# Phase A edge pipeline: K/V/Q products, transposes and copies handled two columns at a time, with the scan lag raised to match

A Trainium2 kernel in raw Bass, reviewed for correctness before it was run.

## The reference

~~~python
import numpy as np
import jax
import jax.numpy as jnp
def _softmax(x, axis=-1):
    return jax.nn.softmax(x, axis=axis)
def _gelu(x):
    return jax.nn.gelu(x, approximate=True)
def _silu(x):
    return jax.nn.silu(x)
def _sigmoid(x):
    return jax.nn.sigmoid(x)
def _layernorm(x, axis=-1, eps=1e-05):
    m = jnp.mean(x, axis=axis, keepdims=True)
    v = jnp.var(x, axis=axis, keepdims=True)
    return (x - m) / jnp.sqrt(v + eps)
def _scatter_add(tgt, idx, src, axis=0):
    return tgt.at[idx].add(src)
def _segment_sum(src, seg, n):
    return jax.ops.segment_sum(src, seg, n)
kernel_name = 'mk_gnn_resnorm_d2_gnn_r64_bcba51'
def setup_inputs(seed: int=0):
    np.random.seed(seed)
    _w = jnp.asarray
    def _rec_inputs():
        import jax
        import jax.numpy as jnp
        _gk = jax.random.key(seed)
        x = -0.000202 + 1 * jax.random.normal(jax.random.fold_in(_gk, 1), (100000, 128), jnp.float32)
        src = jax.random.randint(jax.random.fold_in(_gk, 2), (25000,), 0, 100000, jnp.int32)
        dst = jax.random.randint(jax.random.fold_in(_gk, 3), (25000,), 0, 100000, jnp.int32)
        _o = jnp.argsort(dst, stable=True)
        src = src[_o]
        dst = dst[_o]
        edge_attr_50 = jax.random.uniform(jax.random.fold_in(_gk, 13), (25000, 50), jnp.float32, 0.0, 1)
        edge_weight = jax.random.uniform(jax.random.fold_in(_gk, 15), (25000,), jnp.float32, 0.0, 0.999998)
        return (x, src, dst, edge_attr_50, edge_weight)
    x, src, dst, edge_attr_50, edge_weight = _rec_inputs()
    def _L0_gnn_setup():
        import jax, jax.numpy as jnp
        import numpy as np
        N = 50000
        E = 12500
        D_NODE = 128
        D_MSG = 64
        R = 50
        H = 4
        C = D_MSG // H
        def _segment_softmax(alpha, seg, num_segments):
            amax = jax.ops.segment_max(alpha, seg, num_segments=num_segments)
            amax = jnp.where(jnp.isfinite(amax), amax, 0.0)
            ex = jnp.exp(alpha - amax[seg])
            den = jax.ops.segment_sum(ex, seg, num_segments=num_segments)
            return ex / den[seg]
        key = jax.random.key(seed)
        ks = jax.random.split(key, 16)
        s = 0.05
        inp = {'x': jax.random.normal(ks[0], (N, D_NODE), dtype=jnp.float32), 'edge_attr': jax.random.uniform(ks[1], (E, R), dtype=jnp.float32), 'edge_index': jax.random.randint(ks[2], (2, E), 0, N, dtype=jnp.int64), 'batch': jnp.zeros((N,), dtype=jnp.int64), 'W_n2m': jax.random.normal(ks[3], (D_NODE, D_MSG), dtype=jnp.float32) * s, 'W_edge': jax.random.normal(ks[4], (R, D_MSG), dtype=jnp.float32) * s, 'W_q': jax.random.normal(ks[5], (D_MSG, D_MSG), dtype=jnp.float32) * s, 'b_q': jnp.zeros((D_MSG,), dtype=jnp.float32), 'W_k': jax.random.normal(ks[6], (D_MSG, D_MSG), dtype=jnp.float32) * s, 'b_k': jnp.zeros((D_MSG,), dtype=jnp.float32), 'W_v': jax.random.normal(ks[7], (D_MSG, D_MSG), dtype=jnp.float32) * s, 'b_v': jnp.zeros((D_MSG,), dtype=jnp.float32), 'W_e': jax.random.normal(ks[8], (D_MSG, D_MSG), dtype=jnp.float32) * s, 'W_skip': jax.random.normal(ks[9], (D_MSG, D_MSG), dtype=jnp.float32) * s, 'b_skip': jnp.zeros((D_MSG,), dtype=jnp.float32), 'W_beta': jax.random.normal(ks[10], (3 * D_MSG, 1), dtype=jnp.float32) * s, 'W_m2n': jax.random.normal(ks[11], (D_MSG, D_NODE), dtype=jnp.float32) * s}
        return inp
    _L0_gnn_all = _L0_gnn_setup()
    _L0_gnn_in = {k: v for k, v in _L0_gnn_all.items() if k in ('W_n2m', 'W_edge', 'W_q', 'b_q', 'W_k', 'b_k', 'W_v', 'b_v', 'W_e', 'W_skip', 'b_skip', 'W_beta', 'W_m2n')}
    del _L0_gnn_all
    def _L1_gnn_setup():
        import jax, jax.numpy as jnp
        import numpy as np
        N_NODES = 50000
        N_EDGES = 10000
        D_IN = 128
        D_HID = 128
        key = jax.random.key(seed)
        ks = jax.random.split(key, 7)
        X = jax.random.normal(ks[0], (N_NODES, D_IN), dtype=jnp.float32)
        w1 = jax.random.normal(ks[1], (D_IN, D_HID), dtype=jnp.float32) * 0.05
        w2 = jax.random.normal(ks[2], (D_IN, D_HID), dtype=jnp.float32) * 0.05
        b = jax.random.normal(ks[3], (D_HID,), dtype=jnp.float32) * 0.05
        edge_weight = jax.random.uniform(ks[4], (N_EDGES,), dtype=jnp.float32)
        edge_src = jax.random.randint(ks[5], (N_EDGES,), 0, N_NODES, dtype=jnp.int32)
        edge_dst = jax.random.randint(ks[6], (N_EDGES,), 0, N_NODES, dtype=jnp.int32)
        return {'X': X, 'w1': w1, 'w2': w2, 'b': b, 'edge_weight': edge_weight, 'edge_src': edge_src, 'edge_dst': edge_dst}
    _L1_gnn_all = _L1_gnn_setup()
    _L1_gnn_in = {k: v for k, v in _L1_gnn_all.items() if k in ('w1', 'w2', 'b')}
    del _L1_gnn_all
    return {'x': x, 'src': src, 'dst': dst, 'edge_attr_50': edge_attr_50, 'edge_weight': edge_weight, 'L0_gnn_W_n2m': _L0_gnn_in['W_n2m'], 'L0_gnn_W_edge': _L0_gnn_in['W_edge'], 'L0_gnn_W_q': _L0_gnn_in['W_q'], 'L0_gnn_b_q': _L0_gnn_in['b_q'], 'L0_gnn_W_k': _L0_gnn_in['W_k'], 'L0_gnn_b_k': _L0_gnn_in['b_k'], 'L0_gnn_W_v': _L0_gnn_in['W_v'], 'L0_gnn_b_v': _L0_gnn_in['b_v'], 'L0_gnn_W_e': _L0_gnn_in['W_e'], 'L0_gnn_W_skip': _L0_gnn_in['W_skip'], 'L0_gnn_b_skip': _L0_gnn_in['b_skip'], 'L0_gnn_W_beta': _L0_gnn_in['W_beta'], 'L0_gnn_W_m2n': _L0_gnn_in['W_m2n'], 'L1_gnn_w1': _L1_gnn_in['w1'], 'L1_gnn_w2': _L1_gnn_in['w2'], 'L1_gnn_b': _L1_gnn_in['b']}
def reference(x, src, dst, edge_attr_50, edge_weight, L0_gnn_W_n2m, L0_gnn_W_edge, L0_gnn_W_q, L0_gnn_b_q, L0_gnn_W_k, L0_gnn_b_k, L0_gnn_W_v, L0_gnn_b_v, L0_gnn_W_e, L0_gnn_W_skip, L0_gnn_b_skip, L0_gnn_W_beta, L0_gnn_W_m2n, L1_gnn_w1, L1_gnn_w2, L1_gnn_b):
    import jax
    import jax.numpy as jnp
    def _L0_gnn_ref(x, edge_attr, edge_index, batch, W_n2m, W_edge, W_q, b_q, W_k, b_k, W_v, b_v, W_e, W_skip, b_skip, W_beta, W_m2n):
        import jax, jax.numpy as jnp
        import numpy as np
        N = 50000
        E = 12500
        D_NODE = 128
        D_MSG = 64
        R = 50
        H = 4
        C = D_MSG // H
        def _segment_softmax(alpha, seg, num_segments):
            amax = jax.ops.segment_max(alpha, seg, num_segments=num_segments)
            amax = jnp.where(jnp.isfinite(amax), amax, 0.0)
            ex = jnp.exp(alpha - amax[seg])
            den = jax.ops.segment_sum(ex, seg, num_segments=num_segments)
            return ex / den[seg]
        src, dst = (edge_index[0], edge_index[1])
        n = x.shape[0]
        xm = x @ W_n2m
        e = edge_attr @ W_edge
        q = (xm @ W_q + b_q).reshape(n, H, C)
        k = (xm @ W_k + b_k).reshape(n, H, C)
        v = (xm @ W_v + b_v).reshape(n, H, C)
        ee = (e @ W_e).reshape(-1, H, C)
        k_e = k[src] + ee
        alpha = jnp.sum(q[dst] * k_e, axis=-1) / jnp.sqrt(jnp.float32(C))
        alpha = _segment_softmax(alpha, dst, n)
        msg = (v[src] + ee) * alpha[..., None]
        out = jax.ops.segment_sum(msg, dst, num_segments=n).reshape(n, H * C)
        x_r = xm @ W_skip + b_skip
        beta = jax.nn.sigmoid(jnp.concatenate([out, x_r, out - x_r], axis=-1) @ W_beta)
        out = beta * x_r + (1.0 - beta) * out
        return out @ W_m2n
    def _L1_gnn_ref(X, w1, w2, b, edge_weight, edge_src, edge_dst):
        import jax, jax.numpy as jnp
        import numpy as np
        N_NODES = 50000
        N_EDGES = 10000
        D_IN = 128
        D_HID = 128
        X0 = jnp.einsum('ab,bc->ac', X, w1)
        X1 = jnp.einsum('ab,bc->ac', X, w2)
        msgs = X1[edge_src] * edge_weight[:, None]
        agg = jax.ops.segment_sum(msgs, edge_dst, num_segments=X.shape[0])
        return jax.nn.relu(X0 + agg + b)
    edge_index = jnp.stack([src, dst])
    batch0 = jnp.zeros((100000,), jnp.int32)
    x = _layernorm(x + _L0_gnn_ref(x, edge_attr_50, edge_index, batch0, L0_gnn_W_n2m, L0_gnn_W_edge, L0_gnn_W_q, L0_gnn_b_q, L0_gnn_W_k, L0_gnn_b_k, L0_gnn_W_v, L0_gnn_b_v, L0_gnn_W_e, L0_gnn_W_skip, L0_gnn_b_skip, L0_gnn_W_beta, L0_gnn_W_m2n), axis=-1)
    x = _layernorm(x + _L1_gnn_ref(x, L1_gnn_w1, L1_gnn_w2, L1_gnn_b, edge_weight, src, dst), axis=-1)
    return x
_drawn_inputs = setup_inputs
def setup_inputs(seed=0):
    import zlib
    import numpy as np
    out = dict(_drawn_inputs(seed))
    spreads = {'L0_gnn_b_q': (0.0, 0.8),
     'L0_gnn_b_k': (0.0, 2.0),
     'L0_gnn_b_v': (0.0, 2.0),
     'L0_gnn_b_skip': (0.0, 0.409)}
    factors = {'edge_attr_50': 8.0,
     'L0_gnn_W_edge': 8.0,
     'L0_gnn_W_q': 8.0,
     'L0_gnn_W_k': 28.834,
     'L0_gnn_W_v': 9.287,
     'L0_gnn_W_e': 7.247,
     'L0_gnn_W_beta': 8.0}
    for name, (base, spread) in spreads.items():
        noise = np.random.default_rng([zlib.crc32(name.encode()), seed]).standard_normal(out[name].shape)
        drawn = base * np.exp(spread * noise) if base else spread * noise
        out[name] = jnp.asarray(drawn.astype(out[name].dtype))
    for name, factor in factors.items():
        out[name] = (out[name] * factor).astype(out[name].dtype)
    return out
~~~

## The kernel before

This version passed the check below.

Parts that the change does not touch are left out, as marked.

~~~python
from contextlib import ExitStack
import concourse.bass as bass
from concourse import mybir
F32 = mybir.dt.float32
BF16 = mybir.dt.bfloat16
I32 = mybir.dt.int32
ALU = mybir.AluOpType
ACT = mybir.ActivationFunctionType
AX_X = mybir.AxisListType.X
P = 128
D = 128
DM = 64
R = 50
H = 4
C = DM // H
NJ = 4
GN = NJ * P
U = 4
EPS = 1e-5
TOP = 88.0
FAR = 1e38
LEAD = 60.0
NZ = 3
NP = 1
QSCALE = 1.0 / C ** 0.5
def wait(eng, sem, value):
    if not (isinstance(value, int) and value <= 0):
        eng.wait_ge(sem, value)
def live(k, lag, n):
    return not isinstance(k, int) or 0 <= k - lag < n
def back(k, u, it, lag):
    return k - lag, (u - lag) % U, it + (u - lag) // U
def uses(n, slot):
    return -(-(n - slot) // U)
def run_steps(eng, n, lag, step):
    first, whole = max(1, -(-lag // U)), (n - 1) // U
    for k in range(first * U):
        step(k, k % U, k // U)
    with eng.Fori(first, whole) as it:
        for u in range(U):
            step(it * U + u, u, it)
    for k in range(whole * U, n + lag):
        step(k, k % U, k // U)
def all_steps(n, lag, step):
    for k in range(n + lag):
        step(k, k % U, k // U)
def gnn_kernel(nc, x, xT, src, dst, ea, eaT, ew, w_n2mT, w_edgeT, w_q, b_q, w_k, b_k, w_v, b_v,
               w_e, w_skip, b_skip, w_beta, w_m2n, w_1, w_2, b_1, out):
    N = x.shape[0]
    E = src.shape[1]
    T = -(-E // (P * U)) * U
    EP = P * T
    G = -(-N // (GN * U)) * U
    assert G == T and G * GN - N < GN and EP - E < T
    VLAST = T - (EP - E)
# ... lines 56 to 58 left out
    GC = G1 + 8
    E1 = 8
    UV = 12
    TC = T // 4
    SCANS = H + H * C
    h_tab = nc.dram_tensor("h_tab", (N, D), F32, kind="Internal").ap()
    h_two = nc.dram_tensor("h_two", (GC * GN, D), F32, kind="Internal").ap()
    hd_scr = nc.dram_tensor("hd_scr", (T2, P, 2 * D), F32, kind="Internal").ap()
    dst_tab = nc.dram_tensor("dst_s", (EP + 2, 1), I32, kind="Internal").ap()
    ea_s = nc.dram_tensor("ea_s", (EP, R), F32, kind="Internal").ap()
    ea_t = ea_s.rearrange("(p t) r -> p t r", p=P)
    eaT_s = nc.dram_tensor("eaT_s", (T2, R, 2 * P), F32, kind="Internal").ap()
    src_tab = nc.dram_tensor("src_s", (E, 1), I32, kind="Internal").ap()
    ew_tab = nc.dram_tensor("ew_s", (E, 1), F32, kind="Internal").ap()
    dst_s, src_s, ew_s = (tab.rearrange("n a -> a n") for tab in (dst_tab, src_tab, ew_tab))
    with ExitStack() as ctx:
        def sb(name, shape, dt=F32):
            return ctx.enter_context(nc.sbuf_tensor(name, shape, dt))
        def sem(name):
            return ctx.enter_context(nc.semaphore(name))
        pt = ctx.enter_context(nc.psum_tensor("pt", [P, 2, 512], F32))
        pk = ctx.enter_context(nc.psum_tensor("pk", [P, 2, 512], F32))
        pd = ctx.enter_context(nc.psum_tensor("pd", [P, 2, NJ, 256], F32))
# ... lines 82 to 173 left out
        CH = EP // 8
# ... lines 175 to 191 left out
        S = {n: sem(n) for n in (
# ... lines 193 to 207 left out
        UG = U + 2
        GL = U
# ... lines 210 to 218 left out
        def store_group(eng, tab, st, j, ju):
            if isinstance(j, int) and j == G - 1:
                for q in range(U):
                    eng.wait_ge(ring[st][q], last - (16 if q == ju else 0))
            eng.dma_start(rows_of(tab, j), hout[ju]).then_inc(ring[st][ju], 16)
        val_row = val[:, :, :, :].rearrange("p h c t -> p (h c t)")
# ... lines 225 to 238 left out
        def _(sp):
# ... lines 240 to 253 left out
            sp.dma_start(ew_t[P - 1:P, 0:VLAST], ew[0:1, (P - 1) * T:E]).then_inc(S["edge_in"], 16)
            sp.wait_ge(S["drops"], 1)
            sp.dma_start(drop_row, drop_p).then_inc(S["drop_in"], 16)
            sp.wait_ge(S["rows"], 1)
            for i in range(3):
                sp.dma_start(bias3[i:i + 1, :], brow_b[0:1, i, :]).then_inc(S["rows_in"], 16)
            sp.wait_ge(S["r_o"], 1)
            sp.dma_start(r_o[DM:P, 1, :], r_o[0:DM, 0, :]).then_inc(S["rows_in"], 16)
            sp.wait_ge(S["ea_cp"], 16)
            sp.wait_ge(S["ordered"], 1)
            def step_a(k, u, it):
                j = k - 2
                if j >= 0 and j % 2 == 0:
                    if j == 2 * E1:
                        sp.wait_ge(S["ea_cp2"], 16)
                    wait(sp, S["kv_a"], j - 2)
                    sp.dma_start(pair[0:R, j // 2 % 2, :], eaT_s[j // 2, :, :]).then_inc(ring["ea_in"][j // 2 % 2], 16)
                if live(k, 0, T):
                    wait(sp, S["pre_d1"], k - U + 1)
                    sp.dma_start(xg[:, u, :], rows_of(x, k)).then_inc(ring["xg_in"][u], 16)
                    wait(sp, S["mm_d1"], k - U + 1)
                    sp.dma_start(xgT[:, u, :], xT[k, :, :]).then_inc(ring["xgT_in"][u], 16)
            all_steps(T, 2, step_a)
            for q in range(U):
                sp.wait_ge(ring["h_st"][q], last)
            def load_h(g):
                if U <= g < G1:
                    sp.wait_ge(S["u_d2"], g - U + 1)
                elif g >= G1 + UV:
                    sp.wait_ge(S["u_d2"], g - UV + 1)
                if g == G1:
                    sp.wait_ge(S["os_b1"], T2)
                if g == GC:
                    for q in range(U):
                        sp.wait_ge(ring["h_sc"][q], 32 * uses(T2, q))
                sp.dma_start(h_rows(g), rows_of(h_two if g < GC else h_tab, g)).then_inc(h_sem(g), 16)
            for g in range(GC):
                sp.dma_start(rows_of(h_two, g), rows_of(h_tab, g)).then_inc(S["h_cp"], 16)
# ... lines 292 to 306 left out
            for q in range(U):
                sp.wait_ge(ring["hd_st"][q], 16 * uses(T2, q))
            for q in range(T4):
                u = q % U
# ... lines 311 to 319 left out
        def _(gp):
            gp.memset(ident[:, :], 0.0).then_inc(S["id0"], 1)
            gp.wait_ge(S["id0"], 1)
            gp.affine_select(out=ident[:, :], in_=ident[:, :], compare_op=ALU.not_equal, fill=1.0, base=0,
# ... lines 324 to 326 left out
            with gp.If(unsorted > 0):
# ... lines 328 to 332 left out
                gp.iota(eidx.bitcast(I32), [[1, T]], base=0, channel_multiplier=T).then_inc(S["g_iota"], 1)
                gp.memset(ea_in[:, 0, :], 0.0).then_inc(S["g_one"], 1)
                gp.wait_ge(S["g_one"], 1)
                gp.wait_ge(S["ranked"], 1)
                top_edge, top_place = gp.to_reg(E - 1), gp.to_reg(E)
                def send(t, last_row, seen):
                    col = lambda a: a[:, bass.ds(t, 1)]
                    gp.dma_start(ea_in[0:P - 1, 0, :], ea[0:(P - 1) * T, :].rearrange("(p t) r -> p t r", t=T)
                                 [:, bass.ds(t, 1), :].rearrange("p a r -> p (a r)")).then_inc(S["g_ea"], 16)
                    if last_row:
                        gp.dma_start(ea_in[P - 1:P, 0, :], ea[bass.ds(t + (P - 1) * T, 1), :]).then_inc(S["g_ea"], 16)
                    gp.tensor_copy(idx2[:, 0, 0:1], col(rank_i)).then_inc(S["g_one"], 1)
                    gp.tensor_copy(idx2[:, 0, 1:2], col(rank1_i)).then_inc(S["g_one"], 1)
# ... lines 346 to 348 left out
                    gp.wait_ge(S["g_one"], 1 + 5 * (t + 1))
                    gp.wait_ge(S["g_ea"], seen + (32 if last_row else 16))
                    gp.sem_inc(S["issued"], 1)
                    for tab, one, i, top in ((src_tab[:, :], one_src.bitcast(I32), 0, top_edge),
# ... lines 353 to 372 left out
                with gp.Fori(0, T2) as q:
                    for i in range(2):
# ... lines 375 to 377 left out
                        gp.dma_start(eaT_s[bass.ds(q, 1), :, i * P:(i + 1) * P].rearrange("a r p -> p (a r)"),
                                     ea_in[:, 0, :], allow_slow_non_contiguous=True).then_inc(S["g_turn"], 16)
                        gp.wait_ge(S["g_turn"], q * 64 + (32 * i + 32))
                gp.wait_ge(S["g_back"], 7 * 16)
# ... lines 382 to 384 left out
            for k in range(T):
                u = k % U
                if k >= U:
                    gp.wait_ge(S["t_a"], k - U + 1)
                gp.indirect_dma_start(out=ring_a[:, u, :], out_offset=None, in_=x[:, :],
                                      in_offset=bass.IndirectOffsetOnAxis(ap=gidx[:, k, 0:1], axis=0))\
# ... lines 391 to 397 left out
            for k in range(T2):
# ... lines 399 to 401 left out
                for i in range(2):
                    gp.indirect_dma_start(out=h_tab[:, :],
                                          out_offset=bass.IndirectOffsetOnAxis(ap=sidx[:, 2 * k + i:2 * k + i + 1], axis=0),
                                          in_=hd2[u][:, i * D:(i + 1) * D], in_offset=None, bounds_check=top_row,
                                          oob_is_err=False).then_inc(ring["h_sc"][u], 16)
            for q in range(U):
                gp.wait_ge(ring["h_sc"][q], 32 * uses(T2, q))
            gp.wait_ge(S["t_a"], T)
            gp.wait_ge(S["mm_b1"], T2)
            for q in range(U):
                gp.wait_ge(ring["hd_st"][q], 16 * uses(T2, q))
            for k in range(T + GL):
                if k < T:
# ... lines 415 to 420 left out
                if j >= 0:
                    gp.wait_ge(hs_in[j % UG], 16 * (j // UG + 1))
                    gp.tensor_tensor(agg[:, j, :], agg[:, j, :], ew_t[:, j:j + 1].to_broadcast([P, D]),
                                     ALU.mult).then_inc(S["agg_b2"], 1)
            for q in range(U):
                gp.wait_ge(ring["z_st"][q], last)
            for k in range(T):
# ... lines 428 to 430 left out
                gp.indirect_dma_start(out=out[:, :],
                                      out_offset=bass.IndirectOffsetOnAxis(ap=sidx[:, k:k + 1], axis=0),
                                      in_=hout[q % U][:, i * D:(i + 1) * D], in_offset=None, bounds_check=top_row,
                                      oob_is_err=False).then_inc(ring["z_sc"][q % U], 16)
        @block.tensor
        def _(pe):
            pe.wait_ge(S["w_in"], 16 * 16)
            pe.matmul(pk[:, 0, 0:3 * DM], n2mT, kvq_w, start=True, stop=True).then_inc(S["wprod"], 1)
            pe.matmul(pk[0:R, 1, 0:DM], edgeT, e_w, start=True, stop=True).then_inc(S["wprod"], 1)
            pe.matmul(pt[0:DM, 0, 0:P], skip_w, n2mT, start=True, stop=True).then_inc(S["wprod"], 1)
            pe.wait_ge(S["wcopy"], 2)
            pe.matmul(pt[:, 1, 0:D + 1], wnsT, r_c[:, :], start=True, stop=True).then_inc(S["wprod"], 1)
            pe.matmul(pd[0:1, 0, 0, 0:D + 1], bskip, r_c[:, :], start=True, stop=True).then_inc(S["wprod"], 1)
            pe.wait_ge(S["wcopy"], 5)
            pe.wait_ge(S["rows_in"], 4 * 16)
            pe.wait_ge(S["id1"], 1)
            for k in range(T + 2):
                if k > 1:
                    j = k - 2
                    pe.wait_ge(S["xsT_a"], j + 1)
                    pe.wait_ge(ring["ea_in"][j // 2 % 2], 16 * (j // 4 + 1))
                    if j > 1:
                        pe.wait_ge(S["v_a"], j - 1)
                        pe.wait_ge(S["pr_a"], j - 1)
                    pe.matmul(pk[:, j % 2, 0:3 * DM], pair[:, j // 2 % 2, j % 2 * P:(j % 2 + 1) * P], b_kvq[:, :],
                              start=True, stop=False)
                    pe.matmul(pk[:, j % 2, 0:2 * DM], xT_two[:, j + 2, :], a_kv[:, :], start=False, stop=False)
                    pe.matmul(pk[:, j % 2, 2 * DM:3 * DM], xT_two[:, j, :], a_q[:, :], start=False, stop=True)\
                        .then_inc(S["kv_a"], 1)
                if k < T:
                    u = k % U
                    pe.wait_ge(ring["xs_in"][u], 16 * (k // U + 1))
                    pe.wait_ge(ring["xd_in"][u], 16 * (k // U + 1))
                    if k > 1:
                        pe.wait_ge(S["xsT_a"], k - 1)
                    for w in range(4):
                        pe.matmul(pt[:, u % 2, 2 * P:4 * P], ones3[:, :], bias3[:, 0:2 * P], start=True, stop=True)
                    pe.transpose(pt[:, u % 2, 0:P], ring_b[:, u, :], ident[:, :])
                    pe.transpose(pt[:, u % 2, P:2 * P], ring_a[:, u, :], ident[:, :]).then_inc(S["t_a"], 1)
                    pe.wait_ge(ring["xgT_in"][u], 16 * (k // U + 1))
                    if k > 1:
                        pe.wait_ge(S["pre_d1"], k - 1)
                    for b in range(2):
                        pe.matmul(pd[:, u % 2, 2 * b:2 * b + 2, 0:D + 1], ones3[:, :], bias_x2,
                                  start=True, stop=False)
                        for j in (2 * b, 2 * b + 1):
                            mm = pe.matmul(pd[:, u % 2, j, 0:D + 1], xgT[:, u, j * P:(j + 1) * P], w_sx[:, 0:D + 1],
                                           start=False, stop=j % 2 == 1)
                    mm.then_inc(S["mm_d1"], 1)
            pe.wait_ge(S["sc"], 1)
            pe.transpose(pt[0:H, 0, 0:P], sum_a[:, 0:H], ident[:, :])
            pe.transpose(pt[0:H, 0, P:2 * P], sum_b[:, 0:H], ident[:, :]).then_inc(S["sc_pe"], 1)
            pe.wait_ge(S["sc"], 2)
            pe.transpose(pt[:, 1, 0:H], cumT[0:H, 0:P], ident[0:H, 0:H])
            pe.transpose(pt[:, 1, H:2 * H], cumT[0:H, 1:P + 1], ident[0:H, 0:H]).then_inc(S["sc_pe"], 1)
            pe.wait_ge(S["sc"], 4)
            pe.transpose(pt[0:DM + H, 0, 0:P], sum_a[:, 0:DM + H], ident[:, :])
            pe.transpose(pt[0:DM + H, 0, P:2 * P], sum_b[:, 0:DM + H], ident[:, :]).then_inc(S["sc_pe"], 1)
            pe.wait_ge(S["sc"], 5)
            pe.transpose(pt[:, 1, 0:DM + H], cumT[0:DM + H, 0:P], ident[0:DM + H, 0:DM + H]).then_inc(S["sc_pe"], 1)
            pe.wait_ge(S["sc"], 6)
            def b1_turn(k):
                pe.wait_ge(S["os_b1"], k + 1)
                if k > 0:
                    pe.wait_ge(S["oT_b1"], k)
                pe.transpose(pt[:, 1, 0:P], o3[:, k % 2, :], ident[:, :]).then_inc(S["t_b1"], 1)
            def b1_product(j):
                pe.wait_ge(S["oT_b1"], j + 1)
                if j > 1:
                    pe.wait_ge(S["pre_b1"], j - 1)
                for i in range(2):
# ... lines 502 to 504 left out
                    mm = pe.matmul(pd_bank[:, j % 2, i, 0:D + 1], oT[j % 3], r_o[:, i, :], start=False, stop=True)
                mm.then_inc(S["mm_b1"], 1)
            def d2_turn(g):
                pe.wait_ge(h_sem(g), h_uses(g))
                if g == G1:
                    pe.wait_ge(S["oT_b1"], T2)
                elif 0 < g <= G1 + 1:
                    pe.wait_ge(S["hT_d2"], g if g < G1 else g - 1)
                elif g > 0:
                    pe.wait_ge(S["hT_d2"], g - 1)
                for i in range(NJ):
                    mm = pe.transpose(pt[:, bank_of(g), i * P:(i + 1) * P], h_rows(g)[:, i * D:(i + 1) * D], ident[:, :])
                mm.then_inc(S["t_d2"], 1)
            def d2_product(g):
                pe.wait_ge(S["hT_d2"], g + 1)
# ... lines 520 to 523 left out
                for i in range(NJ):
                    mm = pe.matmul(pk[:, g % 2, i * D:(i + 1) * D], xgT[:, g % 2, i * P:(i + 1) * P],
                                   w1_sb[:, :], start=False, stop=i == NJ - 1)
                mm.then_inc(S["mm_d2"], 1)
            b1_turn(0)
            b1_turn(1)
# ... lines 530 to 541 left out
            def carry_turns():
                pe.wait_ge(S["sc"], 7)
                pe.transpose(pt[:, 0, 0:P], sum_a, ident[:, :])
                pe.transpose(pt[:, 0, P:2 * P], sum_b, ident[:, :]).then_inc(S["sc_pe"], 1)
            def carry_product():
                pe.wait_ge(S["sc"], 8)
                pe.matmul(pt[:, 1, 0:D], cumT[:, 0:P], w2_sb[:, :], start=True, stop=True).then_inc(S["sc_pe"], 1)
            for k in range(T4 + 1):
                if k < T4:
# ... lines 551 to 557 left out
                    for i in range(NJ):
                        mm = pe.transpose(pd_bank[:, u, 1, i * P:(i + 1) * P], agg[:, NJ * k + i, :], ident[:, :])
                    mm.then_inc(S["t_c"], 1)
                if k == 2:
                    carry_product()
                if k > 0:
# ... lines 564 to 571 left out
                    for i in range(NJ):
                        o = pk[:, j % 2, i * D:(i + 1) * D]
                        pe.matmul(o, xgT[:, j % 2, i * P:(i + 1) * P], w1_sb[:, :], start=False, stop=False)
                        mm = pe.matmul(o, xgT[:, 2 + j % 2, i * P:(i + 1) * P], w2_sb[:, :], start=False,
                                       stop=i == NJ - 1)
                    mm.then_inc(S["mm_c"], 1)
                if k == 1:
                    carry_turns()
        def inv_std(act, spread, per, log_v, r, mv_sem, lv_sem, rs_sem, j):
            wait(act, mv_sem, j + 1)
            act.activation(log_v, spread, ACT.Ln, bias=eps_c[:, 0:1], scale=per).then_inc(lv_sem, 1)
            wait(act, lv_sem, j + 1)
            act.activation(r, log_v, ACT.Exp, scale=-0.5).then_inc(rs_sem, 1)
        def exp_minus(act, e, logit, sign, cl_sem, em_sem, j):
            act.activation(e, logit, ACT.Relu, bias=top_c[:, 0:1], scale=sign).then_inc(cl_sem, 1)
            wait(act, cl_sem, j + 1)
            act.activation(e, e, ACT.Exp, bias=top_c[:, 0:1], scale=-1.0).then_inc(em_sem, 1)
        eps_c = sb("eps_c", [P, 1])
        top_c = sb("top_c", [P, 1])
        @block.scalar
        def _(act):
# ... lines 593 to 609 left out
            act.wait_ge(S["wprod"], 3)
            act.activation(wnsT, pt[0:DM, 0, 0:P], ACT.Copy).then_inc(S["wcopy"], 1)
            act.wait_ge(S["edge_in"], 7 * 16)
            act.dma_start(eaT_s[0:E1, :, :].rearrange("q r n -> (q r) n"), eaT[0:E1, :, :].rearrange("q r n -> (q r) n"))\
                .then_inc(S["ea_cp"], 16)
            act.dma_start(eaT_s[E1:T2, :, :].rearrange("q r n -> (q r) n"),
                          eaT[E1:T2, :, :].rearrange("q r n -> (q r) n")).then_inc(S["ea_cp2"], 16)
            act.wait_ge(S["wprod"], 4)
            act.activation(w_sx[:, 0:D + 1], pt[:, 1, 0:D + 1], ACT.Copy).then_inc(S["wcopy"], 1)
            def scale_rows(ju, n, first=0):
                for i in range(first, n):
                    ins = act.activation(hout[ju][:, i * D:(i + 1) * D], hpre[:, ju, i * D:(i + 1) * D],
                                         ACT.Identity, bias=nb_of(ju, i), scale=rs_of(ju, i))
                return ins
            act.wait_ge(S["z_cp"], 16)
            def chunk_exps(c):
                cols = slice(c * TC, (c + 1) * TC)
                act.wait_ge(S["log_a"], c + 1)
                act.activation(decay, decay, ACT.Exp)
                act.activation(alpha[:, :, cols], alpha[:, :, cols], ACT.Exp).then_inc(S["sc_act"], 1)
            def step_a(k, u, it):
                c = k // TC - 1
                if 0 <= c < 3 and k % TC == 2 + 5:
                    chunk_exps(c)
                if live(k, 2, T):
                    j, ju, _ = back(k, u, it, 2)
                    wait(act, S["kv_a"], j + 1)
                    wait(act, S["pr_a"], j - 1)
                    kv = pk[:, ju % 2, DM:2 * DM].rearrange("p (h c) -> p h c", h=H)
                    vo = val[:, :, :, j] if isinstance(j, int) else \
                        val[:, :, :, bass.ds(j, 1)].rearrange("p h c a -> p h (c a)")
                    act.activation(vo, kv, ACT.Copy).then_inc(S["v_a"], 1)
                    act.activation(q_sb[:, ju % 2, :], pk[:, ju % 2, 2 * DM:3 * DM], ACT.Copy).then_inc(S["q_a"], 1)
                if live(k, 0, T):
                    wait(act, S["t_a"], k + 1)
                    wait(act, S["kv_a"], k - 1)
                    act.activation(xT_two[:, k:k + 3:2, :], pt[:, u % 2, 0:2 * P].rearrange("p (a n) -> p a n", a=2),
                                   ACT.Copy).then_inc(S["xsT_a"], 1)
                    wait(act, S["mm_d1"], k + 1)
                    wait(act, S["pre_d1"], k - 1)
                    exp_minus(act, em[:, u % 2, :], pd[:, u % 2, :, D], -1.0, S["cl_d1"], S["em_d1"], k)
                if live(k, 3, T):
                    g, gu, itg = back(k, u, it, 3)
                    wait(act, S["nb_d1"], g + 1)
                    wait(act, ring["h_st"][gu], 16 * itg)
                    scale_rows(gu, NJ - 1)
                if live(k, 1, T):
                    j, ju, _ = back(k, u, it, 1)
                    wait(act, S["bn_d1"], j + 1)
                    act.activation(lv[:, ju, :, :], stats[:, ju, :, :, 2], ACT.Ln, bias=eps_c[:, 0:1], scale=1.0 / D)\
                        .then_inc(S["lv_d1"], 1)
                if live(k, 3, T):
                    scale_rows(gu, NJ, NJ - 1).then_inc(S["na_d1"], 1)
                if live(k, 1, T):
                    wait(act, S["lv_d1"], j + 1)
                    act.activation(rs[:, ju, :, :], lv[:, ju, :, :], ACT.Exp, scale=-0.5).then_inc(S["rs_d1"], 1)
                if live(k, 4, T):
                    g, gu, _ = back(k, u, it, 4)
                    wait(act, S["na_d1"], g + 1)
                    store_group(act, h_tab, "h_st", g, gu)
            all_steps(T, 4, step_a)
# ... lines 671 to 674 left out
            def b1_evict(k):
                act.wait_ge(S["t_b1"], k + 1)
                if k > 2:
                    act.wait_ge(S["mm_b1"], k - 2)
                act.activation(oT[k % 3], pt[:, 1, 0:P], ACT.Copy).then_inc(S["oT_b1"], 1)
            def b1_gate(j):
                act.wait_ge(S["mm_b1"], j + 1)
# ... lines 682 to 684 left out
                act.activation(pair[:, j % 2, :].rearrange("p (i f) -> p i f", i=2),
                               pd_bank[:, j % 2, :, D + 1:2 * D + 1], ACT.Copy).then_inc(S["xb_b1"], 1)
            def b1_rows(j):
                ju = j % U
# ... lines 689 to 696 left out
            def d2_evict(g):
                act.wait_ge(S["t_d2"], g + 1)
                if g > 1:
                    act.wait_ge(S["mm_d2"], g - 1)
                act.activation(xgT[:, g % 2, :], pt[:, bank_of(g), :], ACT.Copy).then_inc(S["hT_d2"], 1)
            def d2_rows(g):
                act.wait_ge(S["out_d2"], g + 1)
# ... lines 704 to 735 left out
            def c_evict(k):
# ... lines 737 to 742 left out
                act.activation(xgT[:, u, :], pd_bank[:, u, 0, :], ACT.Copy)
                act.activation(xgT[:, 2 + u, :], pd_bank[:, u, 1, :], ACT.Copy).then_inc(S["tc_c"], 1)
            for g in range(G1, G + 5):
                if g < G:
# ... lines 747 to 763 left out
        def _(dve):
# ... lines 765 to 794 left out
            dve.wait_ge(S["drop_in"], 16)
            dve.reduce_max(drop_i, drop_row, AX_X).then_inc(S["checked"], 1)
            dve.wait_ge(S["checked"], 1)
            unsorted = dve.value_load(drop_i, min_val=0, max_val=1)
            with dve.If(unsorted > 0):
# ... lines 800 to 808 left out
                for c in range(EP // CH):
                    some = dst_all[:, c * CH:(c + 1) * CH]
                    with dve.Fori(0, T) as t:
# ... lines 812 to 814 left out
                        dve.scalar_tensor_tensor(out=hits, in0=some, scalar=own, in1=hits, op0=ALU.is_equal,
                                                 op1=ALU.mult).then_inc(S["g_rank"], 1)
                        dve.wait_ge(S["g_rank"], t * 4 + (done + 2))
                        dve.scalar_tensor_tensor(out=hits, in0=some, scalar=own, in1=hits, op0=ALU.is_lt,
                                                 op1=ALU.add).then_inc(S["g_rank"], 1)
                        dve.wait_ge(S["g_rank"], t * 4 + (done + 3))
                        dve.reduce_sum(part[:, bass.ds(t, 1)], hits, AX_X).then_inc(S["g_rank"], 1)
                        dve.wait_ge(S["g_rank"], t * 4 + (done + 4))
                    done += 4 * T
# ... lines 824 to 845 left out
            dve.wait_ge(S["wcopy"], 3)
            dve.tensor_tensor(w_sx[:, D + 1:2 * D + 1], ident[:, :], w_sx[:, 0:D], ALU.subtract).then_inc(S["wcopy"], 1)
            dve.tensor_scalar(brow[0:1, D + 1:2 * D + 1], pd[0:1, 0, 0, 0:D], -1.0, None, ALU.mult)
            link(dve.tensor_copy(brow[0:1, 0:D + 1], pd[0:1, 0, 0, 0:D + 1]))
# ... lines 850 to 854 left out
            dve.tensor_copy(em[:, 0, 0:1], top_c[:, 0:1]).then_inc(S["wcopy"], 1)
            def pair_stats(ju, pairs):
                for i in range(pairs):
                    two = hpre[:, ju, 2 * i * D:2 * (i + 1) * D].rearrange("p (j f) -> p f j", j=2)
                    ins = dve.bn_stats(stats[:, ju, i, :, :].rearrange("p j s -> p (j s)"), two)
                return ins
            def neg_mean(ju, pairs):
                return dve.scalar_tensor_tensor(out=nb[:, ju, 0:pairs, :], in0=stats[:, ju, 0:pairs, :, 1],
                                                scalar=-1.0, in1=rs[:, ju, 0:pairs, :], op0=ALU.mult, op1=ALU.mult)
# ... lines 864 to 872 left out
            def last_piece():
                wait(dve, S["piece_a"], pieces[0])
            def local_max(c, h):
                m = mloc[h // 2]
# ... lines 877 to 886 left out
                return dve.tensor_tensor(decay, decay, far[:, c * TC:(c + 1) * TC].rearrange("p (a t) -> p a t", a=1)
                                         .to_broadcast([P, H, TC]), ALU.add)
            def weigh(c, i, n):
                h, q = i // n, i % n
                w = C // n
                vh = val[:, h, q * w:(q + 1) * w, c * TC:(c + 1) * TC]
                return dve.tensor_tensor(vh, vh, alpha[:, h, c * TC:(c + 1) * TC].rearrange("p (a t) -> p a t", a=1)
                                         .to_broadcast([P, w, TC]), ALU.mult)
            def run_scan(c, i):
                a, b = c * TC, (c + 1) * TC
                h = i if i < H else (i - H) // C
                row = alpha[:, h, :] if i < H else val[:, h, (i - H) % C, :]
                return dve.tensor_tensor_scan(row[:, a:b], decay[:, h, :], row[:, a:b],
                                              row[:, a - 1:a] if c else 0.0, ALU.mult, ALU.add)
            def scan_piece(k):
                c, s = (k - 2) // TC - 1, (k - 2) % TC
                if c < 0:
                    return
                if s < 2:
                    dve.wait_ge(S["al_a"], (c + 1) * TC)
                    last_piece()
                    local_max(c, 2 * s)
                    piece_done(local_max(c, 2 * s + 1))
                elif s < 4:
                    last_piece()
                    piece_done(below_max(c, s - 2))
                elif s == 4:
                    last_piece()
                    cut_runs(c).then_inc(S["log_a"], 1)
                elif 7 <= s < 15:
                    dve.wait_ge(S["sc_act"], c + 1)
                    dve.wait_ge(S["v_a"], (c + 1) * TC)
                    weigh(c, 2 * (s - 7), 4)
                    piece_done(weigh(c, 2 * (s - 7) + 1, 4))
                elif s >= 15:
                    last_piece()
                    run_scan(c, 2 * (s - 15))
                    piece_done(run_scan(c, 2 * (s - 15) + 1))
            def step_a(k, u, it):
                if live(k, 2, T):
                    j, ju, _ = back(k, u, it, 2)
                    wait(dve, S["q_a"], j + 1)
                    dve.scalar_tensor_tensor(out=prod[:, ju % 2, :], in0=pk[:, ju % 2, 0:DM], scalar=QSCALE,
                                             in1=q_sb[:, ju % 2, :], op0=ALU.mult, op1=ALU.mult).then_inc(S["pr_a"], 1)
                scan_piece(k)
                if live(k, 0, T):
                    wait(dve, S["em_d1"], k + 1)
                    dve.tensor_scalar(ep[:, u % 2, :], em[:, u % 2, :], -1.0, -1.0, ALU.mult, ALU.add)\
                        .then_inc(S["ep_d1"], 1)
                if live(k, 2, T):
                    wait(dve, S["pr_a"], j + 1)
                    ao = alpha[:, :, j:j + 1] if isinstance(j, int) else alpha[:, :, bass.ds(j, 1)]
                    dve.reduce_sum(ao, prod[:, ju % 2, :].rearrange("p (h c) -> p h c", h=H), AX_X)\
                        .then_inc(S["al_a"], 1)
                if live(k, 0, T):
                    wait(dve, S["ep_d1"], k + 1)
                    dve.reciprocal(beta[:, u % 2, :], ep[:, u % 2, :]).then_inc(S["be_d1"], 1)
                if live(k, 0, T):
                    wait(dve, ring["xg_in"][u], 16 * (it + 1))
                    wait(dve, S["na_d1"], k - U + 1)
                    wait(dve, S["be_d1"], k + 1)
                    for i in range(NJ):
                        ins = dve.scalar_tensor_tensor(
                            out=hpre[:, u, i * D:(i + 1) * D], in0=pd[:, u % 2, i, 0:D],
                            scalar=beta[:, u % 2, i:i + 1], in1=xg[:, u, i * D:(i + 1) * D],
                            op0=ALU.mult, op1=ALU.add)
                    ins.then_inc(S["pre_d1"], 1)
                if live(k, 2, T):
                    g, gu, _ = back(k, u, it, 2)
                    wait(dve, S["rs_d1"], g + 1)
                    neg_mean(gu, NJ // 2).then_inc(S["nb_d1"], 1)
                if live(k, 0, T):
                    wait(dve, S["pre_d1"], k + 1)
                    pair_stats(u, NJ // 2).then_inc(S["bn_d1"], 1)
            all_steps(T, 2, step_a)
            dve.wait_ge(S["na_d1"], T)
            dve.wait_ge(S["al_a"], T)
            last_piece()
            for h in range(H):
                ins = local_max(3, h)
            link(ins)
            for i in range(2):
                dve.tensor_copy(sum_a[:, 2 * i:2 * i + 2], mloc[i][:, :, T])
            dve.tensor_copy(sum_b[:, 0:H], pfar[:, T - 1:T].to_broadcast([P, H])).then_inc(S["sc"], 1)
            below_max(3, 0)
            link(below_max(3, 1))
            cut_runs(3).then_inc(S["log_a"], 1)
            dve.memset(cumT[0:H, 0:1], -FAR)
            dve.wait_ge(S["sc_pe"], 1)
            link(dve.tensor_copy(keepT[0:H, :], pt[0:H, 0, P:2 * P]))
            dve.tensor_tensor_scan(cumT[0:H, 1:P + 1], keepT[0:H, :], pt[0:H, 0, 0:P], -FAR, ALU.add, ALU.max)\
                .then_inc(S["sc"], 1)
            dve.wait_ge(S["v_a"], T)
            dve.wait_ge(S["sc_act"], 4)
            for h in range(H):
                weigh(3, h, 1)
            dve.wait_ge(S["mm_d1"], G)
            dve.wait_ge(S["sc_pe"], 2)
            link(dve.tensor_copy(carm[:, :], pt[:, 1, 0:2 * H]))
            for h in range(H):
                dve.tensor_scalar(cexp[:, h, :], mloc[h // 2][:, h % 2, 1:T + 1], carm[:, h:h + 1], -LEAD,
                                  ALU.subtract, ALU.max)
            dve.scalar_tensor_tensor(out=fade[:, H:2 * H], in0=carm[:, 0:H], scalar=pfar[:, T - 1:T],
                                     in1=carm[:, H:2 * H], op0=ALU.add, op1=ALU.subtract)
            for i in range(2):
                ins = dve.tensor_tensor(fade[:, 2 * i:2 * i + 2], mloc[i][:, :, T], carm[:, H + 2 * i:H + 2 * i + 2],
                                        ALU.subtract)
            link(ins)
# ... lines 995 to 1009 left out
            dve.tensor_tensor_scan(cumT[0:DM + H, 1:P + 1], keepT[0:DM + H, :], pt[0:DM + H, 0, 0:P], 0.0,
                                   ALU.mult, ALU.add).then_inc(S["sc"], 1)
            for q in range(U):
                dve.wait_ge(ring["h_st"][q], last)
# ... lines 1014 to 1028 left out
            def b1_gather_o(k):
                if k > 1:
                    dve.wait_ge(S["t_b1"], k - 1)
                dve.tensor_tensor(o3[:, k % 2, :].rearrange("p (i h c) -> p h c i", i=2, h=H),
                                  val[:, :, :, 2 * k:2 * k + 2],
                                  alpha[:, :, 2 * k:2 * k + 2].rearrange("p h (a i) -> p h a i", a=1)
                                  .to_broadcast([P, H, C, 2]), ALU.mult).then_inc(S["os_b1"], 1)
            def b1_mix(j):
                ju = j % U
# ... lines 1038 to 1066 left out
            def run_sum(t):
# ... lines 1068 to 1070 left out
                if t > 0:
                    dve.scalar_tensor_tensor(out=agg[:, t, :], in0=agg[:, t - 1, :], scalar=same[:, t:t + 1],
                                             in1=agg[:, t, :], op0=ALU.mult, op1=ALU.add).then_inc(S["run_b2"], 1)
            def d2_relu(j):
                ju = j % U
# ... lines 1076 to 1169 left out
_OUT = ((100000, 128), "float32")
def kernel(**inputs):
# ... lines 1172 to 1197 left out
    args = {k: nc.dram_tensor(f"in_{k}", v.shape, _mybir.dt.from_np(v.dtype), kind="ExternalInput").ap()
            for k, v in arrays.items()}
    out = nc.dram_tensor("out_z", _OUT[0], _mybir.dt.from_np(_np.dtype(_OUT[1])), kind="ExternalOutput").ap()
# ... lines 1201 to 1204 left out
~~~

## The change

The change halves the number of small copies, Q·K products and head sums in the edge phase by working on pairs of edge columns. Four transposes fill one `pt` bank and leave in a single copy to `xT_two`, and both `pk` banks are filled in one turn. The V and Q copies, the Q·K product and the head sums then each run once per pair. Semaphores `xsT_a`, `kv_a`, `v_a`, `q_a`, `pr_a` and `al_a` now count pairs, and the chunked scan starts `LAG_S = 6` steps behind instead of 2. The PE warm-up matmuls move from the now full `pt` bank to the unused half of each `pk` bank.

~~~diff
--- before.py
+++ after.py
@@ -21,8 +21,10 @@
 FAR = 1e38
 LEAD = 60.0
 NZ = 3
 NP = 1
+WARM = 2
+LAG_S = 6
 QSCALE = 1.0 / C ** 0.5
 def wait(eng, sem, value):
     if not (isinstance(value, int) and value <= 0):
         eng.wait_ge(sem, value)
@@ -265,9 +267,9 @@
                 j = k - 2
                 if j >= 0 and j % 2 == 0:
                     if j == 2 * E1:
                         sp.wait_ge(S["ea_cp2"], 16)
-                    wait(sp, S["kv_a"], j - 2)
+                    wait(sp, S["kv_a"], j // 2 - 1)
                     sp.dma_start(pair[0:R, j // 2 % 2, :], eaT_s[j // 2, :, :]).then_inc(ring["ea_in"][j // 2 % 2], 16)
                 if live(k, 0, T):
                     wait(sp, S["pre_d1"], k - U + 1)
                     sp.dma_start(xg[:, u, :], rows_of(x, k)).then_inc(ring["xg_in"][u], 16)
@@ -443,31 +445,32 @@
             pe.matmul(pd[0:1, 0, 0, 0:D + 1], bskip, r_c[:, :], start=True, stop=True).then_inc(S["wprod"], 1)
             pe.wait_ge(S["wcopy"], 5)
             pe.wait_ge(S["rows_in"], 4 * 16)
             pe.wait_ge(S["id1"], 1)
-            for k in range(T + 2):
-                if k > 1:
-                    j = k - 2
-                    pe.wait_ge(S["xsT_a"], j + 1)
-                    pe.wait_ge(ring["ea_in"][j // 2 % 2], 16 * (j // 4 + 1))
-                    if j > 1:
-                        pe.wait_ge(S["v_a"], j - 1)
-                        pe.wait_ge(S["pr_a"], j - 1)
-                    pe.matmul(pk[:, j % 2, 0:3 * DM], pair[:, j // 2 % 2, j % 2 * P:(j % 2 + 1) * P], b_kvq[:, :],
-                              start=True, stop=False)
-                    pe.matmul(pk[:, j % 2, 0:2 * DM], xT_two[:, j + 2, :], a_kv[:, :], start=False, stop=False)
-                    pe.matmul(pk[:, j % 2, 2 * DM:3 * DM], xT_two[:, j, :], a_q[:, :], start=False, stop=True)\
-                        .then_inc(S["kv_a"], 1)
+            for k in range(T + 3):
+                if k > 3 and k % 2 == 0:
+                    e = (k - 4) // 2
+                    pe.wait_ge(S["xsT_a"], e + 1)
+                    pe.wait_ge(ring["ea_in"][e % 2], 16 * (e // 2 + 1))
+                    if e > 0:
+                        pe.wait_ge(S["v_a"], e)
+                        pe.wait_ge(S["pr_a"], e)
+                    for i in range(2):
+                        for w in range(WARM):
+                            pe.matmul(pk[:, i, 2 * P:4 * P], ones3[:, :], bias3[:, 0:2 * P], start=True, stop=True)
+                        pe.matmul(pk[:, i, 0:3 * DM], pair[:, e % 2, i * P:(i + 1) * P], b_kvq[:, :],
+                                  start=True, stop=False)
+                        pe.matmul(pk[:, i, 0:2 * DM], xT_two[:, 2 * e + 2 + i, :], a_kv[:, :], start=False, stop=False)
+                        mm = pe.matmul(pk[:, i, 2 * DM:3 * DM], xT_two[:, 2 * e + i, :], a_q[:, :], start=False, stop=True)
+                    mm.then_inc(S["kv_a"], 1)
                 if k < T:
-                    u = k % U
+                    u, e, i = k % U, k // 2, k % 2
                     pe.wait_ge(ring["xs_in"][u], 16 * (k // U + 1))
                     pe.wait_ge(ring["xd_in"][u], 16 * (k // U + 1))
-                    if k > 1:
-                        pe.wait_ge(S["xsT_a"], k - 1)
-                    for w in range(4):
-                        pe.matmul(pt[:, u % 2, 2 * P:4 * P], ones3[:, :], bias3[:, 0:2 * P], start=True, stop=True)
-                    pe.transpose(pt[:, u % 2, 0:P], ring_b[:, u, :], ident[:, :])
-                    pe.transpose(pt[:, u % 2, P:2 * P], ring_a[:, u, :], ident[:, :]).then_inc(S["t_a"], 1)
+                    if i == 0 and e > 1:
+                        pe.wait_ge(S["xsT_a"], e - 1)
+                    pe.transpose(pt[:, e % 2, i * P:(i + 1) * P], ring_b[:, u, :], ident[:, :])
+                    pe.transpose(pt[:, e % 2, (2 + i) * P:(3 + i) * P], ring_a[:, u, :], ident[:, :]).then_inc(S["t_a"], 1)
                     pe.wait_ge(ring["xgT_in"][u], 16 * (k // U + 1))
                     if k > 1:
                         pe.wait_ge(S["pre_d1"], k - 1)
                     for b in range(2):
@@ -628,27 +631,29 @@
                 act.activation(decay, decay, ACT.Exp)
                 act.activation(alpha[:, :, cols], alpha[:, :, cols], ACT.Exp).then_inc(S["sc_act"], 1)
             def step_a(k, u, it):
                 c = k // TC - 1
-                if 0 <= c < 3 and k % TC == 2 + 5:
+                if 0 <= c < 3 and k % TC == LAG_S + 5:
                     chunk_exps(c)
-                if live(k, 2, T):
-                    j, ju, _ = back(k, u, it, 2)
-                    wait(act, S["kv_a"], j + 1)
-                    wait(act, S["pr_a"], j - 1)
-                    kv = pk[:, ju % 2, DM:2 * DM].rearrange("p (h c) -> p h c", h=H)
-                    vo = val[:, :, :, j] if isinstance(j, int) else \
-                        val[:, :, :, bass.ds(j, 1)].rearrange("p h c a -> p h (c a)")
-                    act.activation(vo, kv, ACT.Copy).then_inc(S["v_a"], 1)
-                    act.activation(q_sb[:, ju % 2, :], pk[:, ju % 2, 2 * DM:3 * DM], ACT.Copy).then_inc(S["q_a"], 1)
+                if k % 2 == 0 and 0 <= k - 2 < T:
+                    e = (k - 2) // 2
+                    act.wait_ge(S["t_a"], 2 * e + 2)
+                    if e > 0:
+                        act.wait_ge(S["kv_a"], e)
+                    act.activation(xT_two[:, 2 * e:2 * e + 4, :], pt[:, e % 2, :].rearrange("p (a n) -> p a n", a=4),
+                                   ACT.Copy).then_inc(S["xsT_a"], 1)
                 if live(k, 0, T):
-                    wait(act, S["t_a"], k + 1)
-                    wait(act, S["kv_a"], k - 1)
-                    act.activation(xT_two[:, k:k + 3:2, :], pt[:, u % 2, 0:2 * P].rearrange("p (a n) -> p a n", a=2),
-                                   ACT.Copy).then_inc(S["xsT_a"], 1)
                     wait(act, S["mm_d1"], k + 1)
                     wait(act, S["pre_d1"], k - 1)
                     exp_minus(act, em[:, u % 2, :], pd[:, u % 2, :, D], -1.0, S["cl_d1"], S["em_d1"], k)
+                if k % 2 == 1 and 0 <= k - 3 < T:
+                    e = (k - 3) // 2
+                    act.wait_ge(S["kv_a"], e + 1)
+                    if e > 0:
+                        act.wait_ge(S["pr_a"], e)
+                    kv = pk[:, :, DM:2 * DM].rearrange("p i (h c) -> p h c i", h=H)
+                    act.activation(val[:, :, :, 2 * e:2 * e + 2], kv, ACT.Copy).then_inc(S["v_a"], 1)
+                    act.activation(q_sb[:, :, :], pk[:, :, 2 * DM:3 * DM], ACT.Copy).then_inc(S["q_a"], 1)
                 if live(k, 3, T):
                     g, gu, itg = back(k, u, it, 3)
                     wait(act, S["nb_d1"], g + 1)
                     wait(act, ring["h_st"][gu], 16 * itg)
@@ -898,13 +903,13 @@
                 row = alpha[:, h, :] if i < H else val[:, h, (i - H) % C, :]
                 return dve.tensor_tensor_scan(row[:, a:b], decay[:, h, :], row[:, a:b],
                                               row[:, a - 1:a] if c else 0.0, ALU.mult, ALU.add)
             def scan_piece(k):
-                c, s = (k - 2) // TC - 1, (k - 2) % TC
+                c, s = (k - LAG_S) // TC - 1, (k - LAG_S) % TC
                 if c < 0:
                     return
                 if s < 2:
-                    dve.wait_ge(S["al_a"], (c + 1) * TC)
+                    dve.wait_ge(S["al_a"], -(-(c + 1) * TC // 2))
                     last_piece()
                     local_max(c, 2 * s)
                     piece_done(local_max(c, 2 * s + 1))
                 elif s < 4:
@@ -914,31 +919,33 @@
                     last_piece()
                     cut_runs(c).then_inc(S["log_a"], 1)
                 elif 7 <= s < 15:
                     dve.wait_ge(S["sc_act"], c + 1)
-                    dve.wait_ge(S["v_a"], (c + 1) * TC)
+                    dve.wait_ge(S["v_a"], -(-(c + 1) * TC // 2))
                     weigh(c, 2 * (s - 7), 4)
                     piece_done(weigh(c, 2 * (s - 7) + 1, 4))
                 elif s >= 15:
                     last_piece()
                     run_scan(c, 2 * (s - 15))
                     piece_done(run_scan(c, 2 * (s - 15) + 1))
             def step_a(k, u, it):
-                if live(k, 2, T):
-                    j, ju, _ = back(k, u, it, 2)
-                    wait(dve, S["q_a"], j + 1)
-                    dve.scalar_tensor_tensor(out=prod[:, ju % 2, :], in0=pk[:, ju % 2, 0:DM], scalar=QSCALE,
-                                             in1=q_sb[:, ju % 2, :], op0=ALU.mult, op1=ALU.mult).then_inc(S["pr_a"], 1)
+                e = (k - 4) // 2
+                pairs = k % 2 == 0 and 0 <= e < T2
+                if pairs:
+                    dve.wait_ge(S["q_a"], e + 1)
+                    if e > 0:
+                        dve.wait_ge(S["al_a"], e)
+                    dve.scalar_tensor_tensor(out=prod[:, :, :], in0=pk[:, :, 0:DM], scalar=QSCALE, in1=q_sb[:, :, :],
+                                             op0=ALU.mult, op1=ALU.mult).then_inc(S["pr_a"], 1)
                 scan_piece(k)
                 if live(k, 0, T):
                     wait(dve, S["em_d1"], k + 1)
                     dve.tensor_scalar(ep[:, u % 2, :], em[:, u % 2, :], -1.0, -1.0, ALU.mult, ALU.add)\
                         .then_inc(S["ep_d1"], 1)
-                if live(k, 2, T):
-                    wait(dve, S["pr_a"], j + 1)
-                    ao = alpha[:, :, j:j + 1] if isinstance(j, int) else alpha[:, :, bass.ds(j, 1)]
-                    dve.reduce_sum(ao, prod[:, ju % 2, :].rearrange("p (h c) -> p h c", h=H), AX_X)\
-                        .then_inc(S["al_a"], 1)
+                if pairs:
+                    dve.wait_ge(S["pr_a"], e + 1)
+                    dve.reduce_sum(alpha[:, :, 2 * e:2 * e + 2].rearrange("p h i -> p i h"),
+                                   prod[:, :, :].rearrange("p i (h c) -> p i h c", h=H), AX_X).then_inc(S["al_a"], 1)
                 if live(k, 0, T):
                     wait(dve, S["ep_d1"], k + 1)
                     dve.reciprocal(beta[:, u % 2, :], ep[:, u % 2, :]).then_inc(S["be_d1"], 1)
                 if live(k, 0, T):
@@ -957,11 +964,11 @@
                     neg_mean(gu, NJ // 2).then_inc(S["nb_d1"], 1)
                 if live(k, 0, T):
                     wait(dve, S["pre_d1"], k + 1)
                     pair_stats(u, NJ // 2).then_inc(S["bn_d1"], 1)
-            all_steps(T, 2, step_a)
+            all_steps(T, LAG_S, step_a)
             dve.wait_ge(S["na_d1"], T)
-            dve.wait_ge(S["al_a"], T)
+            dve.wait_ge(S["al_a"], T2)
             last_piece()
             for h in range(H):
                 ins = local_max(3, h)
             link(ins)
@@ -975,9 +982,9 @@
             dve.wait_ge(S["sc_pe"], 1)
             link(dve.tensor_copy(keepT[0:H, :], pt[0:H, 0, P:2 * P]))
             dve.tensor_tensor_scan(cumT[0:H, 1:P + 1], keepT[0:H, :], pt[0:H, 0, 0:P], -FAR, ALU.add, ALU.max)\
                 .then_inc(S["sc"], 1)
-            dve.wait_ge(S["v_a"], T)
+            dve.wait_ge(S["v_a"], T2)
             dve.wait_ge(S["sc_act"], 4)
             for h in range(H):
                 weigh(3, h, 1)
             dve.wait_ge(S["mm_d1"], G)
~~~

## The check

The check is the build for the chip, then a run in the instruction-level simulator with its race detector on. The run must end, and the outputs must be finite and agree with the reference within bounds. The ways it can end:

A. it passes
B. a data race: two accesses to the same memory (SBUF, PSUM or DRAM) that nothing orders, a PSUM bank conflict among them
C. a semaphore race: a wait that different increments can meet, or an increment or clear that is not ordered with a wait and can change what the wait sees
D. deadlock or hang: instructions wait on each other for ever, whether the build finds the cycle, the simulator stops, or the run times out
E. NaN or inf turns up in an output or on the way
F. wrong values: finite, but they differ from the reference by more than the check allows
G. a read of memory that was never written or still holds another tile's data, or an access out of bounds
H. the build refuses the kernel: no space, an operand or instruction that the hardware rules do not allow, or a check of the builder such as low-precision accumulation
I. the chip stops the program with an error

## The review, before the run

Sizes: E = 25000 gives T = G = 196, T2 = 98, TC = 49. Pairs are e = 0..97.

**Trip counts.**
- ACT `xsT_a` runs at even k = 2..196, and V/Q at odd k = 3..197. Both give 98 trips inside `all_steps(T, 4)`.
- PE products run at even k = 4..198 inside `range(T + 3)`, 98 trips.
- DVE pairs run at k = 2e + 4, the last at 198, inside `range(202)`.
- SP loads 98 `pair` slots, and PE expects `16 * (e // 2 + 1)` per ring.
- The final waits `al_a, T2` and `v_a, T2` match.

**`pt`.** Pair e writes all four quarters of bank e%2. ACT waits `t_a >= 2e+2`. PE rewrites the bank for pair e only after `xsT_a >= e-1`, which is the copy of pair e-2. Safe.

**`xT_two`.** Slots 2e and 2e+1 take `ring_b`, and 2e+2 and 2e+3 take `ring_a`. PE reads `2 * e + 2 + i` with `a_kv` and `2 * e + i` with `a_q`, as before. Pair e overwrites the `ring_a` slots of pair e-1, guarded by `act.wait_ge(S["kv_a"], e)`. The top slot is 197, equal to the old maximum k+2. At the end slots 0..195 hold `ring_b`, as in the old code.

**`pk`.** PE refills both banks for pair e after `v_a >= e` and `pr_a >= e`. `pr_a` follows `q_a`, so all three readers are covered. ACT waits `pr_a >= e` before touching pair e, so it does not share a bank with the DVE read of pair e-1. The DVE read follows `q_a`. The warm-up writes columns 256:512 and precedes the `start=True` product over 0:192, so the written-bits it clears do not matter. Reads across two banks already occur on `pd[:, u % 2, :, D]`.

**`q_sb`, `prod`.** Both are now single-buffered as whole tiles. `q_sb` reuse waits on `pr_a >= e`, and `prod` reuse waits on `al_a >= e`. Safe.

**`pair`.** SP waits `kv_a >= e-1`, meaning the product of pair e-2 is done, before rewriting slot e%2. Safe.

**Scan.** `-(-(c + 1) * TC // 2)` gives 25, 49 and 74, the ceilings. DVE needs them at k = 55, 104 and 153. The matching sums ran at k = 52, 100 and 150. ACT exponentials fall at k = 60, 109 and 158, one step after `log_a`. DVE first needs `sc_act` at k = 62, 111 and 160. The last piece is at k = 201, s = 48, scans 66 and 67 of 68.

**Deadlock.** ACT step 2e+3 waits for PE step 2e+4. That turn needs `xsT_a` from ACT step 2e+2, `v_a` from ACT step 2e+1, `pr_a` from DVE step 2e+2 and `pre_d1` from DVE step 2e+1. DVE step 2e+2 needs `q_a` from ACT step 2e+1. Every edge points backwards. The tail also drains: ACT 197 needs PE 198, which needs ACT 196 and DVE 196.

**Shapes.** The V copy is [P,4,16,2] on both sides. The sum reduces [P,2,4,16] into [P,2,4] through `"p h i -> p i h"`. The old output carried a trailing 1, so a strict rank check in the builder would be the only objection. Order and values agree.

**Least trusted place.** The DVE tail deserves the least trust. The last product (k = 198) and the last scan pieces (k = 198..201) now come after `nb_d1` for group 195 (k = 197). The final `h_st` stores therefore no longer imply that they finished. Visible users are ordered otherwise: `val` slots are reloaded after `os_b1`, `decay` is rewritten by DVE only after `last_piece()` and touched by ACT only after `log_a`, and PE waits on `sc`, which follows `al_a, T2` and later `v_a, T2`. Elided lines could still hold an alias or an old count, but none is visible.

Numerics are unchanged, since the same fp32 products and sums are formed.

Chances: A 86%, B 4%, C 1%, D 3%, E 0.5%, F 2%, G 1%, H 2%, I 0.5%.

Forecast: A

## The result

The version passed the check. It also gave the right result on a Trainium2 chip.

## Which parts matter

Each of these was run through the same check:

- the change without its part at lines 447 to 647 (from `for k in range(T + 2):`) of the kernel before: failed with a data race ("RaceCondition: Single-core race (core 0) / WRITE(pair) without proper synchronization with prior op READ(pair) which is PE instruction #45, but this WRITE is only synchronized with PE instructions through #32. The current op is SDMA packets on HWDGE queue of SP (qSPDynamicHW) engines 0,1,2,3,4,5,6,7,8,9 (#29 on engine 0). / Prior Instruction I-5371 :  PE Matmult wait:S[ea_in0]>=16 out=[dt.float32@pk_set+512:[[1024, 128], [1, 192]]] in=[dt.float32@b_kvq_set:[[192, 128], [1, 192]], dt.float32@pair_set+128:[[512, 128], [1, 128]]] start_tensor_calc=True stop")
- the change without its part at lines 651 to 902 (from `if live(k, 3, T):`) of the kernel before: deadlocked ("DeadlockException: Deadlock detected! / simulate(): machine quiescent with 15 timeline(s) still parked — deadlock: /   core 0 I-104: parked on SemWait { wait: SyncWait { sync_type: semaphore, id: 133, ant_name: Some("kv_a"), wait_mode: sem_ge_imm, wait_value: Some(2), wait_reg: None }, receive_overhead_ns: 0 }")
- the change without its part at lines 926 to 940 (from `if live(k, 2, T):`) of the kernel before: deadlocked ("DeadlockException: Deadlock detected! / simulate(): machine quiescent with 35 timeline(s) still parked — deadlock: /   core 0 I-100: parked on SemWait { wait: SyncWait { sync_type: semaphore, id: 143, ant_name: Some("pre_d1"), wait_mode: sem_ge_imm, wait_value: Some(4), wait_reg: None }, receive_overhead_ns: 0 }")

## Why

Six semaphores changed their unit from columns to pairs, so every wait on them had to change too. Two of the three part-left-out runs mix the old unit with the new one, and both failed.

**`pair` slots.** SP rewrites slot e%2 after `wait(sp, S["kv_a"], j // 2 - 1)`. In the new PE code one increment follows both columns of a pair, so at j = 4 a count of 1 means that columns 0 and 1 have been read.

The first run kept this wait but went back to the old PE loop, where each column increments `kv_a`, and to the old ACT lines up to 647; the inserted V and Q pair copies, which belong to the second run's part, stayed. A count of 1 then covers column 0 only. The tool reported `WRITE(pair) without proper synchronization with prior op READ(pair)`. The read uses `pair_set+128` (slot 0, second half), `pk_set+512` (bank 1) and `S[ea_in0]>=16`, which is column 1. Of the slot-0 rewrites, only j = 4 is too weak to cover it, because j = 8 waits for 3.

**Q·K product and head sums.** The third run restored the per-column DVE code. Its column 1, in DVE step 3, begins by waiting for `q_a` at 2. The new ACT code gives that value in step 5, after the copies of pair 1.
- Earlier, in step 4, ACT waits for `nb_d1` at 2. DVE supplies that later in step 3, past its own wait.
- PE at k = 5 waits for `pre_d1` at 4, also due later in DVE step 3. The `kv_a` increment that pair 1 needs comes only at PE k = 6.

So DVE waits for ACT while ACT and PE wait for DVE. The reported wait, `pre_d1` at 4, occurs in PE at k = 5 and in SP at k = 7. The message names no engine, but I-100 lies four below the I-104 of the second run, which is the distance in the SP code from this wait at k = 7 to the `kv_a` wait at k = 8, so the id fits SP.

**V and Q copies.** The second run dropped the inserted copies and put the scan offset back to 2. No printed line then increments `v_a` or `q_a`.
- DVE stops in step 4 on `q_a`, so ACT stops in step 5 on `nb_d1` at 3.
- PE stops at k = 6 on `v_a` at 1, before its second `kv_a` increment.
- SP at k = 8 (j = 6) waits for `kv_a` at 2. Among the printed lines this is the only reachable wait that matches the message.

**PSUM reuse (slips not run).**
- All four quarters of a `pt` bank now hold transposes, and `pe.wait_ge(S["xsT_a"], e - 1)` protects them. Warm-ups left in columns 256:512 before each column's transposes would, at the odd column, overwrite the even column's source-row transpose.
- In `pk` the warm-ups come before the `start=True` product. The Trainium skill's page "PSUM — Partial Sum Buffer" says that such a matmul clears the written bits of the whole bank in the quadrants it writes. Placed inside the group, a warm-up would make the next product overwrite instead of add.
- PE refills both `pk` banks after `v_a` and `pr_a` reach e. `pr_a` follows `q_a`, so all three readers are done.

**Single buffers (slips not run).** `q_sb` waits for `pr_a` at e. `prod` waits for `al_a` at e. The `xT_two` slots shared by neighbouring pairs wait for `kv_a` at e.

**Ends and scan (slips not run).** The last DVE pair falls at k = 198 and the last scan piece at k = 201. `all_steps(T, LAG_S, step_a)` reaches 201. With a lag of 2 in this call alone (`scan_piece` keeping `LAG_S = 6`) it would end at 197, leave `al_a` at 97 and hang the wait for `T2`. The rounded-up counts 25, 49 and 74 cover chunk edges that split a pair.

**Not settled.** The second run hung far before any scan piece, so it says nothing about `LAG_S`. No run isolates the warm-up move, the new `al_a` wait or the speed.

## On a chip

The stated result gives a right answer on a Trainium2 chip, so the values are not open for that run. How often it was repeated and whether it became faster rest on nothing shown. The Trainium skill's page "PSUM — Partial Sum Buffer" says that overlapping access by two engines to one bank and quadrant raises an error and can corrupt data; on that point the semaphore order in the code and this chip run agree.

## The review in hindsight

The forecast was right. Two steps decided it. The review counted every pair semaphore in its new unit ("98 trips", "The final waits `al_a, T2` and `v_a, T2` match"). It then placed waiter and supplier by step number ("DVE step 2e+2 needs `q_a` from ACT step 2e+1"). The first and third runs broke these relations and failed with a race and a deadlock.

One real flaw is the sentence "Every edge points backwards". The list before it omits ACT's `nb_d1` wait, which takes part in the hang of the third run. It also omits same-step edges: DVE step k waits for `em_d1` from ACT step k, which waits for `mm_d1` from PE step k. The review itself names a forward edge, "ACT step 2e+3 waits for PE step 2e+4". There is still no cycle in the version that passed, but a complete list with the order inside each step would have shown it.

The place it trusted least, the DVE tail, is touched by no run on its own. The tail passed as part of the whole.

## What to carry to other kernels

When a semaphore changes from counting items to counting groups, list every wait on it on every engine and restate each in the new unit. A wait that is too small for its increments can be a race, as on `pair`; one that is too large can be a deadlock, as on `q_a`. For each wait, write down the step of the waiter and of the increment, including waits that the change did not touch, because the cycle may close through them. A throwaway `start=True` matmul clears the written bits of its PSUM bank in the quadrants it writes, so check that no accumulation group is open there and that no other engine is still accessing that bank.
